# A change to a kernel

A Trainium2 kernel in raw Bass. Each change is traced through the code before it is run; then its result is given, and at the end why.

## The inputs

The reference program's inputs, by name, type and shape:

~~~text
x: float32 [8, 512, 512]
ctx_2048: float32 [8, 64, 512]
mask_BxS2_ik0: int32 [8, 64]
g_xattn: float32 [1]
g_ffn: float32 [1]
L0_xattn_Wq: float32 [512, 512]
L0_xattn_bq: float32 [512]
L0_xattn_Wk: float32 [512, 512]
L0_xattn_bk: float32 [512]
L0_xattn_Wv: float32 [512, 512]
L0_xattn_bv: float32 [512]
L0_xattn_Wo: float32 [512, 512]
L0_xattn_bo: float32 [512]
L0_xattn_ln_gamma: float32 [512]
L0_xattn_ln_beta: float32 [512]
L0_xattn_residual_scale: float32 []
L0_ffn_gate_w: float32 [2048, 512]
L0_ffn_gate_b: float32 [2048]
L0_ffn_val_w: float32 [2048, 512]
L0_ffn_val_b: float32 [2048]
L0_ffn_out_w: float32 [512, 2048]
L0_ffn_out_b: float32 [512]
~~~

## The kernel

This version passes the check below. Parts that the changes do not touch are left out, as marked.

~~~python
import math
from contextlib import ExitStack
import concourse.bass as bass
# ... lines 4 to 9 stand in the diff
AX = mybir.AxisListType.X
P = 128
EPS = 1e-5
QMAX = 127.0
# ... lines 14 to 16 left out
RS_MAX = 0.3
CLIP = 50.0
# ... lines 19 to 24 stand in the diff
    def __init__(self, sem, per):
        self.sem, self.per = sem, per
    def count(self, row, n):
        return row * self.per + n
def build(nc, x, ctx_in, mask, g_x, g_f, Wq, bq, Wk, bk, Wv, bv, Wo, bo, ln_g, ln_b, res_scale,
          gate_w, gate_b, val_w, val_b, out_w, out_b, out):
    B, S, D = x.shape
    T = ctx_in.shape[1]
    F = gate_w.shape[0]
    NH = 16
    HD = D // NH
    KC = D // P
    FC = F // P
    NT = S // P
    CW = 512
    NCH = F // CW
    HPC = P // HD
    NPAIR = NH // 2
# ... lines 43 to 46 left out
    with es:
        es.enter_context(nc.allow_non_contiguous_dma(reason="small tables"))
        def sb(name, shape, dt=F32):
            return es.enter_context(nc.sbuf_tensor(name, shape, dt))
        def sem(name):
            return es.enter_context(nc.semaphore(name))
        def per_row(name, per):
            return Signal(sem(name), per)
# ... lines 55 to 57 left out
        wg = ternary[:, 0:KC * F].rearrange("p (k f) -> p k f", k=KC)
        wv = ternary[:, KC * F:2 * KC * F].rearrange("p (k f) -> p k f", k=KC)
        wo2 = ternary[:, 2 * KC * F:3 * KC * F].rearrange("p (k d) -> p k d", k=FC)
        setup_area = ternary[:, :].bitcast(F32)
        def area(n):
            return setup_area[:, n * KC * D:(n + 1) * KC * D]
# ... lines 64 to 68 left out
        NA = 12 * KC * D
        arena = sb("arena", [P, NA])
# ... lines 71 to 77 stand in the diff
            both = room(n).bitcast(F16).rearrange("p (two k s) -> p two k s", two=2, k=KC)
            return both[:, 0], both[:, 1]
        cT_hi, cT_lo = high_low(7)
        hT_hi, hT_lo = high_low(8)
        resid = room(9).rearrange("p (t d) -> p t d", t=NT)
        xa = room(10)[:, 0:2 * D].rearrange("p (t d) -> p t d", t=2)
        xres = room(10)[:, 2 * D:].rearrange("p (t d) -> p t d", t=2)
        xq32 = room(11)[:, 0:2 * D].rearrange("p (t d) -> p t d", t=2)
# ... lines 86 to 95 stand in the diff
        outb_b = sb("outb_b", [P, D])
        kcur = sb("kcur", [P, KC, 2 * T])
        vcur = sb("vcur", [P, NPAIR, 2 * HD + 2])
        den_inv = sb("den_inv", [P, NT, NH])
        delta = sb("delta", [P, D])
        x1 = sb("x1", [P, D])
        x1c = sb("x1c", [P, D])
        xqT = sb("xqT", [P, 2, KC, P], F16)
        hidT = sb("hidT", [P, FC, P], F16)
        eye = sb("eye", [P, P])
        eye16 = sb("eye16", [P, P], F16)
# ... lines 107 to 125 left out
        wrec = sb("wrec", [P, 3])
        deq = sb("deq", [P, 3])
        round_c = sb("round_c", [P, 2])
        minus_half = sb("minus_half", [P, 1])
        stats = sb("stats", [P, NT, 3, 6])
        mv = sb("mv", [P, NT, 3, 2])
        var_e = sb("var_e", [P, 3, NT])
        rstd = sb("rstd", [P, 3, NT])
# ... lines 134 to 136 left out
        xr = sb("xr", [P, NT])
        xscale = sb("xscale", [P, NT])
        dgs = sb("dgs", [P, NT])
        dvs = sb("dvs", [P, NT])
        hmax = sb("hmax", [P, NT, 2])
# ... lines 142 to 146 left out
        bank = [psum[:, i * CW:(i + 1) * CW] for i in range(8)]
        psG, psV, psA = bank[0:2], bank[2:4], bank[4:6]
        psT, psO = bank[6], bank[7]
        psPV = psum[:, 4 * CW:6 * CW].rearrange("p (j n) -> p j n", j=NPAIR)
        def half(b):
            return b[:, :].bitcast(F16)
        def low(ap):
            return ap.bitcast(F16).rearrange("p (n two) -> p n two", two=2)[:, :, 0]
        s_tab = sem("tables_loaded")
        s_ctx, s_wk, s_wv, s_wq, s_wo = (sem(f"{n}_loaded") for n in ("ctx", "wk", "wv", "wq", "wo"))
# ... lines 157 to 162 stand in the diff
        s_tanh = sem("tanh_ready")
        s_ctxc = sem("ctx_clean")
# ... lines 165 to 169 left out
        s_wrec = sem("weight_scale_ready")
# ... lines 171 to 174 left out
        s_met_sp, s_met_dve, s_met_pool = (sem(f"{e}_waits_met") for e in ("sync", "vector", "pool"))
# ... lines 176 to 205 left out
        ln_ve = per_row("ln23_var_eps", 2 * NT)
        ln_rs = per_row("ln23_rstd", 2 * NT)
# ... lines 208 to 210 left out
        xc_ready = per_row("x1_centred", NT)
        xm_ready = per_row("x1_max", NT)
# ... lines 213 to 228 stand in the diff
        hs_ready = per_row("hidden_scales", NT)
        hq_ready = per_row("hidden_rounded", NT * 2)
        hid_tr = per_row("hidden_transposed", NT * 2)
        hidT_ready = per_row("hidT_ready", NT * 2)
# ... lines 233 to 235 left out
        def wait(eng, signal, row, n):
            value = signal.count(row, n)
            if isinstance(value, int) and value <= 0:
                return
            eng.wait_ge(signal.sem, value)
        def wait_alone(eng, met, signal, row, n):
            wait(eng, signal, row, n)
            eng.sem_inc(met, 1)
        block = es.enter_context(nc.Block())
        def ahead(row, t, n):
            return row + (t + n) // NT, (t + n) % NT
# ... lines 247 to 255 left out
        SETUP_BANKS = 6
        @block.sync
        def _(sp):
            def bcast(ap, n):
                return ap.rearrange("(a n) -> a n", a=1).to_broadcast([P, n])
            sp.dma_start(blocks(ctx_raw), ctx_in.rearrange("b t d -> (b t) d")
                         .rearrange("(r p) n -> p r n", p=P)).then_inc(s_ctx, 16)
            for dst, src, s in ((wk_raw, Wk, s_wk), (wv_raw, Wv, s_wv), (wq_raw, Wq, s_wq), (wo_raw, Wo, s_wo)):
                sp.dma_start(blocks(dst), src.rearrange("(r p) n -> p r n", p=P)).then_inc(s, 16)
            tables = [(bq_c[:, :], bq.rearrange("(m p) -> p m", p=P)),
                      (bk_c[:, :], bk.rearrange("(m p) -> p m", p=P)),
                      (mask_i[0:T, :], mask.rearrange("b t -> t b")),
                      (mask_i[T:P, :], mask.rearrange("b t -> t b")),
                      (gates[:, 0:1], bcast(g_x, 1)), (gates[:, 1:2], bcast(g_f, 1)),
# ... lines 270 to 277 stand in the diff
            sp.dma_start(gate_raw.rearrange("p (r n) -> p r n", n=D),
# ... lines 279 to 284 stand in the diff
            sp.wait_ge(s_wtr, W_GROUPS)
# ... lines 286 to 291 stand in the diff
                wait_alone(sp, s_met_sp, x1_ready, last, u + 1)
                sp.dma_start(xres[:, t % 2, :], x[row, t * P:(t + 1) * P, :]).then_inc(xt_loaded[t % 2].sem, 16)
            def body(b, prev, ffn, att, pre):
                a, c = b + 1, b + 2
                for t in range(NT):
                    if pre:
                        last, u = ahead(c, t, -2)
                        wait_alone(sp, s_met_sp, h_tr, last, u + 1)
                        sp.dma_start(xa[:, t % 2, :], x[c, t * P:(t + 1) * P, :]).then_inc(xa_loaded[t % 2].sem, 16)
                    if t < 2 and ffn:
                        residual_x(b, t + 2)
                    if t >= 2 and att:
                        residual_x(a, t - 2)
                    if t == 0 and att:
                        wait_alone(sp, s_met_sp, sc_done, a - 1, NPAIR)
                        for i in range(HPC):
                            sp.dma_start(kcur[HD * i:HD * (i + 1), :, (i % 2) * T:(i % 2 + 1) * T],
                                         kT_dram[HD * i:HD * (i + 1), :, a, :]).then_inc(kv_loaded.sem, 16)
                        wait_alone(sp, s_met_sp, pv_done, a - 1, NT)
                        for e in range(2):
# ... lines 312 to 319 stand in the diff
            rows(sp, body)
            for t in range(NT):
                wait(sp, y_stored[t], B - 1, 16)
        @block.gpsimd
        def _(pool):
            G = nc.gpsimd
            G.memset(eye[:], 0.0).then_inc(s_eye, 1)
            pool.wait_ge(s_eye, 1)
# ... lines 328 to 334 stand in the diff
            pool.wait_ge(s_zero, 1)
            for e in range(2):
                G.memset(vcur[e * T:(e + 1) * T, :, 2 * HD + e:2 * HD + e + 1], 1.0).then_inc(s_zero, 1)
            pool.wait_ge(s_zero, 3)
            for n in range(3):
# ... lines 340 to 345 stand in the diff
                G.tensor_tensor(xres[:, t % 2, :], xres[:, t % 2, :], beta_b[:], ALU.add).then_inc(xres_ready.sem, 1)
                for k in range(2):
                    wait(pool, ln_ve, row, 2 * t + k + 1)
                    G.tensor_tensor(rstd[:, 1 + k, t:t + 1], var_e[:, 1 + k, t:t + 1], minus_half[:],
# ... lines 350 to 355 stand in the diff
                wait(pool, y_stored[t], row - 1, 16)
                G.tensor_tensor(resid[:, t, :], x1[:], outb_b[:], ALU.add).then_inc(res_ready.sem, 1)
            def body(b, prev, ffn, att, pre):
                a, c = b + 1, b + 2
                if att:
                    wait(pool, p_ready, a - 1, NPAIR)
                    G.tensor_copy(scur[:, 0:1], att_scale[:, bass.ds(a, 1)])
                    G.tensor_copy(scur[:, 1:2], att_bias[:, bass.ds(a, 1)]).then_inc(mask_set.sem, 1)
                for t in range(NT):
                    if (ffn and t < NT - 1) or (att and t == NT - 1):
                        update(*ahead(b, t, 1))
                    if pre:
# ... lines 368 to 380 stand in the diff
            A = nc.scalar
            act.wait_ge(s_tab, 16 * N_TABLES)
            A.activation(tanh_x[:], gates[:, 0:1], ACT.Tanh)
            A.activation(tanh_f[:], gates[:, 1:2], ACT.Tanh).then_inc(s_tanh, 1)
            for n, raw in enumerate((gate_raw, val_raw, out_raw)):
                act.wait_ge(s_wrec, n + 1)
                for c in range(W_CHUNKS):
                    cols = raw[:, c * F:(c + 1) * F]
                    A.activation(cols, cols, ACT.Identity, scale=wrec[:, n:n + 1],
# ... lines 390 to 411 stand in the diff
                                 bias=shift1[:, t:t + 1]).then_inc(h_ready.sem, 1)
                def h_high(t):
                    wait(act, h_tr, c, t + 1)
                    A.copy(hT_hi[:, :, t * P:(t + 1) * P],
                           psA[1].rearrange("p (k n) -> p k n", k=KC)).then_inc(hi_ready.sem, 1)
                def query(m):
                    wait(act, q_done, a, m + 1)
                    A.activation(qT[:, m, :], psA[(m + 1) % 2][:], ACT.Identity, scale=down_q[:, 0:1],
                                 bias=bq_c[:, m:m + 1]).then_inc(qT_ready.sem, 1)
                def exps(js):
                    for j in js:
                        wait(act, sc_done, a, j + 1)
                        A.activation(probs[:, j, :], psA[(j + 1) % 2][:], ACT.Exp, scale=scur[:, 0:1],
                                     bias=scur[:, 1:2]).then_inc(p_ready.sem, 1)
                def c_high(t):
                    wait(act, c_tr, a, t + 1)
                    if t == 0:
                        wait(act, wo_done, b, NT)
# ... lines 430 to 465 stand in the diff
        def _(dve):
            V = nc.vector
            step = [0]
            def then(ins):
                step[0] += 1
                ins.then_inc(s_step, 1)
                dve.wait_ge(s_step, step[0])
            V.memset(ones[:], 1.0)
            V.memset(round_c[:, 0:1], ROUND)
# ... lines 475 to 485 left out
            dve.wait_ge(s_tab, 16 * N_TABLES)
# ... lines 487 to 530 left out
            then(V.tensor_tensor(rs_down[:], amax[:, 1:2], amax[:, 2:3], ALU.mult))
            then(V.tensor_tensor(rs_down[:], rs_down[:], rs[:], ALU.mult))
            then(V.tensor_scalar(v_all, area(2), up[:, 2:3], None, ALU.mult))
            V.memset(stats[:], 0.0).then_inc(s_kv, 2)
            for n, raw in enumerate((gate_raw, val_raw, out_raw)):
                dve.wait_ge(s_wt[n], 16)
                then(V.tensor_reduce(wsum[:, n, :], raw.rearrange("p (r n) -> p r n", r=16), AX, ALU.add,
                                     apply_absolute_value=True))
                V.tensor_reduce(wsum1[:, n:n + 1], wsum[:, n, :], AX, ALU.add).then_inc(s_wsum, 1)
# ... lines 540 to 545 stand in the diff
                for c in range(W_CHUNKS):
                    dve.wait_ge(s_wround, W_CHUNKS * n + c + 1)
                    cols = raw[:, c * F:(c + 1) * F]
                    V.tensor_scalar(cols, cols, ROUND + 1.0, ROUND - 1.0, ALU.min, ALU.max).then_inc(s_wclip, 1)
                if n == 0:
                    dve.wait_ge(s_kvd, 32)
                for g in range(W_GROUPS):
                    dve.wait_ge(s_wtr, W_GROUPS * n + g + 1)
                    src = half(bank[g % SETUP_BANKS])
                    V.tensor_scalar(ternary[:, (n * W_GROUPS + g) * 1024:(n * W_GROUPS + g + 1) * 1024], src,
# ... lines 556 to 585 stand in the diff
                    wait(dve, res_ready, row, t + 1)
                    V.scalar_tensor_tensor(out=resid[:, t, :], in0=psO[:], scalar=oscale[:, t:t + 1],
# ... lines 588 to 593 stand in the diff
                    n = 2 * t + k + 1
                    V.bn_stats(stats[:, t, 1 + k, :], src).then_inc(ln_stat.sem, 1)
# ... lines 596 to 598 left out
                    V.tensor_scalar(var_e[:, 1 + k, t:t + 1], mv[:, t, 1 + k, 1:2], EPS, None,
                                    ALU.add).then_inc(ln_ve.sem, 1)
                def delta_stats(row, t):
                    wait(dve, wo_done, row, t + 1)
                    V.scalar_tensor_tensor(out=delta[:], in0=psA[0][:], scalar=rs_down[:, 0:1], in1=bo_b[:],
                                           op0=ALU.mult, op1=ALU.add).then_inc(d_ready.sem, 1)
                    wait(dve, d_ready, row, t + 1)
                    mean_var(row, t, 0, delta[:])
                def new_x(row, t):
                    V.scalar_tensor_tensor(out=delta[:], in0=delta[:], scalar=mv[:, t, 1, 0:1], in1=gamma_b[:],
                                           op0=ALU.subtract, op1=ALU.mult).then_inc(sd_ready.sem, 1)
                    wait(dve, sd_ready, row, t + 1)
                    wait(dve, ln_rs, row, 2 * t + 1)
                    wait(dve, xres_ready, row, t + 1)
                    last, u = ahead(row, t, -1)
                    wait(dve, res_ready, last, u + 1)
                    V.scalar_tensor_tensor(out=x1[:], in0=delta[:], scalar=rstd[:, 1, t:t + 1], in1=xres[:, t % 2, :],
                                           op0=ALU.mult, op1=ALU.add).then_inc(x1_ready.sem, 1)
                    wait(dve, x1_ready, row, t + 1)
                    mean_var(row, t, 1, x1[:])
# ... lines 619 to 636 left out
                def x_stats(t):
                    wait(dve, xa_loaded[t % 2], c, 16 * (t // 2 + 1))
                    V.bn_stats(stats[:, t, 0, :], xa[:, t % 2, :]).then_inc(st1.sem, 1)
                    wait_alone(dve, s_met_dve, st1, c, t + 1)
                    V.bn_aggr(mv[:, t, 0, :], stats[:, t, 0, :]).then_inc(ag1.sem, 1)
                    wait(dve, ag1, c, t + 1)
                    V.tensor_scalar(var_e[:, 0, t:t + 1], mv[:, t, 0, 1:2], EPS, None, ALU.add).then_inc(ve1.sem, 1)
                def x_shift(t):
                    wait(dve, rs1, c, t + 1)
                    V.scalar_tensor_tensor(out=shift1[:, t:t + 1], in0=mv[:, t, 0, 0:1], scalar=-1.0,
                                           in1=rstd[:, 0, t:t + 1], op0=ALU.mult, op1=ALU.mult).then_inc(sh1.sem, 1)
                def h_low(t):
                    wait(dve, hi_ready, c, t + 1)
                    V.tensor_tensor(hT_lo[:, :, t * P:(t + 1) * P],
                                    psA[1].rearrange("p (k n) -> p k n", k=KC),
                                    hT_hi[:, :, t * P:(t + 1) * P], ALU.subtract).then_inc(lo_ready.sem, 1)
                def bound(i):
                    wait(dve, p_ready, a, 2 * i + 2)
                    both = probs[:, 2 * i:2 * i + 2, :]
                    V.tensor_scalar(both, both, EXP_HI, EXP_LO, ALU.min, ALU.max).then_inc(p_clip.sem, 1)
                def attention_out(t):
                    wait(dve, pv_done, a, t + 1)
                    V.reciprocal(den_inv[:, t, :].rearrange("p (j e) -> p j e", e=2),
                                 psPV[:, :, 2 * HD:2 * HD + 2]).then_inc(den_ready.sem, 1)
                    last, u = ahead(a, t, -2)
                    wait(dve, c_tr, last, u + 1)
                    wait(dve, den_ready, a, t + 1)
                    V.tensor_tensor(c_tok[:, t % 2, :].rearrange("p (j e d) -> p j e d", e=2, d=HD),
                                    psPV[:, :, 0:2 * HD].rearrange("p j (e d) -> p j e d", e=2),
                                    den_inv[:, t, :].rearrange("p (j e a) -> p j e a", e=2, a=1)
                                    .to_broadcast([P, NPAIR, 2, HD]), ALU.mult).then_inc(c_ready.sem, 1)
                def c_low(t):
                    wait(dve, ch_ready, a, t + 1)
                    cols = slice(t * P, (t + 1) * P)
# ... lines 671 to 726 stand in the diff
            M = nc.tensor
            pe.wait_ge(s_eye, 3)
# ... lines 729 to 735 left out
            def transposed(src, k):
                def write(ps):
                    for r in range(KC):
                        ins = M.transpose(ps[:, r * P:(r + 1) * P], blocks(src)[:, r, k * P:(k + 1) * P], eye[:])
# ... lines 740 to 758 left out
            for n, raw in enumerate((gate_raw, val_raw, out_raw)):
                pe.wait_ge(s_wsum, n + 1)
                M.matmul(psO[:, n:n + 1], ones[:], wsum1[:, n:n + 1], start=True, stop=True).then_inc(s_wtot, 1)
                pe.wait_ge(s_wclip, W_CHUNKS * (n + 1))
                codes = low(raw)
                for g in range(W_GROUPS):
                    done = W_GROUPS * n + g
                    if done >= W_GROUPS * n + SETUP_BANKS:
                        pe.wait_ge(s_wcopy, done - SETUP_BANKS + 1)
                    elif n:
                        pe.wait_ge(s_wcopy, W_GROUPS * n)
                    for i in range(8):
                        if n < 2:
                            k, r = g // 2, 8 * (g % 2) + i
                            src = codes[:, r * D + k * P:r * D + (k + 1) * P]
                        else:
                            k, r = 2 * g + i // KC, i % KC
                            src = codes[:, r * F + k * P:r * F + (k + 1) * P]
                        ins = M.transpose(half(bank[g % SETUP_BANKS])[:, i * P:(i + 1) * P], src, eye16[:])
                    ins.then_inc(s_wtr, 1)
            pe.wait_ge(s_wcopy, 3 * W_GROUPS)
            def body(b, prev, ffn, att, pre):
# ... lines 781 to 800 stand in the diff
                    wait(pe, hq_ready, row, 2 * t + h + 1)
                    if h == 0:
                        last, u = ahead(row, t, -1)
                        wait(pe, y_ready, last, u + 1)
                    else:
                        wait(pe, hidT_ready, row, 2 * t + 1)
                    for i in range(FC // 2):
                        k = h * FC // 2 + i
                        ins = M.transpose(half(psO)[:, i * P:(i + 1) * P], codes[:, k * P:(k + 1) * P], eye16[:])
                    ins.then_inc(hid_tr.sem, 1)
                def down(row, t):
                    wait(pe, hidT_ready, row, 2 * t + 2)
                    for k in range(FC):
                        ins = M.matmul(psO[:], hidT[:, k, :], wo2[:, k, :], start=(k == 0), stop=(k == FC - 1))
                    ins.then_inc(o_done.sem, 1)
# ... lines 816 to 819 left out
                def query(m):
                    if m == 0:
                        wait(pe, lo_ready, a, NT)
                    if m == 1:
                        wait(pe, d_ready, b, 2)
                    if m >= 2:
                        wait(pe, qT_ready, a, m - 1)
                    cols = slice(m * P, (m + 1) * P)
                    products(psA[(m + 1) % 2], [(w[:, k, cols], h[:, k, :]) for k in range(KC)
                                                for w, h in ((wq_hi, hT_hi), (wq_hi, hT_lo), (wq_lo, hT_hi))]
                             ).then_inc(q_done.sem, 1)
# ... lines 831 to 843 left out
                def weighted(t):
                    if t == 0:
                        wait(pe, d_ready, b, NT)
                        if pre:
                            wait(pe, lo_ready, c, 2)
                        wait(pe, p_clip, a, NPAIR // 2)
                    else:
                        wait(pe, c_ready, a, t)
                    for j in range(NPAIR):
                        ins = M.matmul(psPV[:, j, 0:2 * HD + 2], probs[:, j, t * P:(t + 1) * P], vcur[:, j, :],
                                       start=True, stop=True)
                    ins.then_inc(pv_done.sem, 1)
                def c_transpose(t):
                    wait(pe, c_ready, a, t + 1)
                    if t:
                        wait(pe, cl_ready, a, t)
                    else:
                        wait(pe, xqT_ready, b, NT - 1)
                    for k in range(KC):
                        ins = M.transpose(psT[:, k * P:(k + 1) * P], c_tok[:, t % 2, k * P:(k + 1) * P], eye[:])
                    ins.then_inc(c_tr.sem, 1)
# ... lines 865 to 871 left out
                def h_transpose(t):
                    wait(pe, h_ready, c, t + 1)
                    for k in range(KC):
                        ins = M.transpose(psA[1][:, k * P:(k + 1) * P], xa[:, t % 2, k * P:(k + 1) * P], eye[:])
                    ins.then_inc(h_tr.sem, 1)
                for t in range(NT):
                    nxt, last = ahead(b, t, 1), ahead(b, t, -1)
                    update = att if t == NT - 1 else ffn
                    finish = prev if t == 0 else ffn
                    if update:
                        if t == 1 and att:
                            wait(pe, qT_ready, a, KC)
                        if t == 2 and att:
                            wait(pe, p_ready, a, NPAIR)
                        if t == 3:
# ... lines 887 to 905 stand in the diff
                        if att and t == 0:
                            wait(pe, qT_ready, a, KC)
                        if att and t == 1:
                            wait(pe, p_ready, a, NPAIR)
                        if att and t == 2:
                            wait(pe, c_ready, a, NT)
                        h_transpose(t)
                    if update:
                        if att and t == 2:
                            wait(pe, cl_ready, a, NT)
                        xq_transpose(*nxt)
# ... lines 917 to 923 stand in the diff
        'L0_xattn_bk', 'L0_xattn_Wv', 'L0_xattn_bv', 'L0_xattn_Wo', 'L0_xattn_bo', 'L0_xattn_ln_gamma',
# ... lines 925 to 940 left out
~~~

## The check

Each version is built for the chip and then run in the instruction-level simulator with its race detector on. The run must end, and the outputs must be finite and agree with the reference within bounds. A version can fail by a data race, a semaphore race, a deadlock, NaN or inf, wrong values, a read of memory that it has not written, or a refusal by the build. The simulator fills memory that was never written with NaN and refuses most reads of bytes that still belong to an earlier tile.

## Change 1, to the kernel above

~~~diff
--- before.py
+++ after.py
@@ -4,6 +4,7 @@
 from concourse import mybir
 F32 = mybir.dt.float32
 F16 = mybir.dt.float16
+BF16 = mybir.dt.bfloat16
 I32 = mybir.dt.int32
 ALU = mybir.AluOpType
 ACT = mybir.ActivationFunctionType
@@ -19,6 +20,9 @@
 HALF = 1536.0
 TOP = 16384.0
 TINY = 1e-30
+PARTS = 3
+GROUP = 32
+GROUP_OF_PART = (0, 2, 3)
 EXP_HI, EXP_LO = math.exp(CLIP), math.exp(-CLIP)
 ROUND = 12582912.0 + 0x6600
 class Signal:
@@ -71,7 +75,6 @@
         def room(n, k=1):
             return arena[:, n * KC * D:(n + k) * KC * D]
         gs = room(0, 2).rearrange("p (t f) -> p t f", t=2)
-        vs = room(2, 2).rearrange("p (t f) -> p t f", t=2)
         probs = room(4, 2).rearrange("p (j s) -> p j s", j=NPAIR)
         qT = room(6).rearrange("p (k s) -> p k s", k=KC)
         def high_low(n):
@@ -86,10 +89,16 @@
         c_tok = room(11)[:, 2 * D:].rearrange("p (t d) -> p t d", t=2)
         gate_raw, val_raw, out_raw = room(0, 4), room(4, 4), room(0, 4)
         wq_raw, wo_raw = room(8), room(9)
+        bias_left = room(10, 2)
         nan_a, nan_b = area(3), area(4)
         wq_hi, wq_lo, wo_hi, wo_lo = (sb(n, [P, KC, D], F16) for n in ("wq_hi", "wq_lo", "wo_hi", "wo_lo"))
-        gate_bias = sb("gate_bias", [P, F])
-        val_bias = sb("val_bias", [P, F])
+        bias_parts = sb("bias_parts", [P, 2 * F], BF16)
+        inv_cols = sb("inv_cols", [P, 2, 2, P], BF16)
+        inv_rows = sb("inv_rows", [P, 2, 2, P], BF16)
+        inv = sb("inv", [P, 2, 2])
+        inv_deq = sb("inv_deq", [P, 2])
+        ones_p = sb("ones_p", [P, 2, P // GROUP])
+        eye_b16 = sb("eye_b16", [P, P], BF16)
         bo_b = sb("bo_b", [P, D])
         gamma_b = sb("gamma_b", [P, D])
         beta_b = sb("beta_b", [P, D])
@@ -157,6 +166,8 @@
         s_wt = [sem(f"{n}_loaded") for n in ("gate_w", "val_w", "out_w")]
         s_eye = sem("eye_ready")
         s_zero = sem("blocks_zeroed")
+        s_bias0, s_bias = sem("bias_space_zeroed"), sem("biases_loaded")
+        s_bpart = sem("bias_part_step")
         s_step = sem("vector_setup_step")
         s_pe = sem("setup_product")
         s_free = sem("setup_product_copied")
@@ -213,16 +224,17 @@
         xg_ready = per_row("x_gamma", NT)
         xr_ready = per_row("x_gamma_inverse", NT)
         xs_ready = per_row("x_scales", NT)
+        iv_ready = per_row("inverse_scales", NT)
+        iv_part = per_row("inverse_scale_part", NT * PARTS)
+        iv_left = per_row("inverse_scale_left", NT * (PARTS - 1))
         xq_ready = per_row("x_rounded", NT)
         res_ready = per_row("resid_ready", NT)
         xq_tr = per_row("xq_transposed", NT)
         xqT_ready = per_row("xqT_ready", NT)
         g_done = per_row("gate_product", NT * NCH)
         v_done = per_row("val_product", NT * NCH)
-        g_out = per_row("gate_copied", NT * NCH)
-        v_out = per_row("val_copied", NT * NCH)
-        silu_done = per_row("silu_done", NT * 2)
-        hid_ready = per_row("hidden_ready", NT * 2)
+        silu_done = per_row("silu_done", NT * NCH)
+        hid_ready = per_row("hidden_ready", NT * NCH)
         hm_ready = per_row("hidden_max", NT * 2)
         hg_ready = per_row("hidden_gamma", NT)
         hr_ready = per_row("hidden_gamma_inverse", NT)
@@ -270,8 +282,7 @@
                       (gates[:, 2:3], bcast(res_scale, 1)),
                       (delta[:, :], bcast(bv, D)),
                       (bo_b[:, :], bcast(bo, D)), (gamma_b[:, :], bcast(ln_g, D)),
-                      (beta_b[:, :], bcast(ln_b, D)), (outb_b[:, :], bcast(out_b, D)),
-                      (gate_bias[:, :], bcast(gate_b, F)), (val_bias[:, :], bcast(val_b, F))]
+                      (beta_b[:, :], bcast(ln_b, D)), (outb_b[:, :], bcast(out_b, D))]
             assert len(tables) == N_TABLES
             for dst, src in tables:
                 sp.dma_start(dst, src).then_inc(s_tab, 16)
@@ -279,6 +290,11 @@
                          gate_w.rearrange("(r p) n -> p r n", p=P)).then_inc(s_wt[0], 16)
             sp.dma_start(val_raw.rearrange("p (r n) -> p r n", n=D),
                          val_w.rearrange("(r p) n -> p r n", p=P)).then_inc(s_wt[1], 16)
+            sp.wait_ge(s_bias0, 1)
+            for i in GROUP_OF_PART:
+                for n, src in enumerate((gate_b, val_b)):
+                    sp.dma_start(bias_left[GROUP * i:GROUP * i + PARTS, n * F:(n + 1) * F],
+                                 src.rearrange("(a n) -> a n", a=1).to_broadcast([PARTS, F])).then_inc(s_bias, 16)
             sp.wait_ge(s_kv, 2)
             sp.dma_start(kT_dram.rearrange("p m b t -> p (m b t)"), kT_all).then_inc(s_kvd, 16)
             sp.dma_start(v_dram.rearrange("(r p) n -> p r n", p=P), blocks(v_all)).then_inc(s_kvd, 16)
@@ -286,6 +302,7 @@
             sp.dma_start(out_raw.rearrange("p (r n) -> p r n", n=F),
                          out_w.rearrange("(r p) n -> p r n", p=P)).then_inc(s_wt[2], 16)
             sp.wait_ge(s_kvd, 32)
+            sp.wait_ge(s_bpart, 2 * PARTS)
             sp.wait_ge(s_zero, 3)
             def residual_x(row, t):
                 last, u = ahead(row, t, -2)
@@ -312,8 +329,8 @@
                             src = v_dram.rearrange("(b t) (j e d) -> b t j e d", t=T, e=2, d=HD)
                             sp.dma_start(vcur[e * T:(e + 1) * T, :, e * HD:(e + 1) * HD],
                                          src[a, :, :, e, :]).then_inc(kv_loaded.sem, 16)
-                    if (t < 2 and prev) or (t >= 2 and ffn):
-                        store(*ahead(b, t, -2))
+                    if prev if t == 0 else ffn:
+                        store(*ahead(b, t, -1))
             def store(b, t):
                 wait_alone(sp, s_met_sp, y_ready, b, t + 1)
                 sp.dma_start(out[b, t * P:(t + 1) * P, :], resid[:, t, :]).then_inc(y_stored[t].sem, 16)
@@ -328,7 +345,11 @@
             G.affine_select(out=eye[:], in_=eye[:], compare_op=ALU.not_equal, fill=1.0, base=0,
                             pattern=[[-1, P]], channel_multiplier=1).then_inc(s_eye, 1)
             pool.wait_ge(s_eye, 2)
+            G.tensor_copy(eye_b16[:], eye[:])
             G.tensor_copy(eye16[:], eye[:]).then_inc(s_eye, 1)
+            G.memset(inv_cols[:], 0.0)
+            G.memset(ones_p[:], 1.0)
+            G.memset(bias_left, 0.0).then_inc(s_bias0, 1)
             G.memset(kcur[:], 0.0)
             G.memset(minus_half[:], -0.5)
             G.memset(vcur[:], 0.0).then_inc(s_zero, 1)
@@ -340,6 +361,14 @@
                 pool.wait_ge(s_amax1, n + 1)
                 G.partition_all_reduce(amax[:, n:n + 1], amax1[:, n:n + 1], P,
                                        bass.bass_isa.ReduceOp.max).then_inc(s_amax, 1)
+            pool.wait_ge(s_bias, 16 * 2 * PARTS)
+            for i in range(PARTS):
+                rest = slice(GROUP * GROUP_OF_PART[i], P)
+                G.tensor_copy(bias_parts[rest, :], bias_left[rest, :]).then_inc(s_bpart, 1)
+                pool.wait_ge(s_bpart, 2 * i + 1)
+                G.tensor_tensor(bias_left[rest, :], bias_left[rest, :], bias_parts[rest, :],
+                                ALU.subtract).then_inc(s_bpart, 1)
+                pool.wait_ge(s_bpart, 2 * i + 2)
             pool.wait_ge(s_const, 1)
             def update(row, t):
                 wait(pool, xt_loaded[t % 2], row, 16 * (t // 2 + 1))
@@ -350,6 +379,19 @@
                                     ALU.pow).then_inc(ln_rs.sem, 1)
                 last, u = ahead(row, t, -2)
                 wait_alone(pool, s_met_pool, xq_tr, last, u + 1)
+                wait_alone(pool, s_met_pool, xr_ready, row, t + 1)
+                whole, left = inv[:, 0, :], inv[:, 1, :]
+                G.tensor_scalar(whole, inv_deq[:], xr[:, t:t + 1], None, ALU.mult).then_inc(iv_ready.sem, 1)
+                wait(pool, iv_ready, row, t + 1)
+                for j in range(PARTS):
+                    part = inv_cols[:, t % 2, :, j::GROUP]
+                    src = left if j else whole
+                    G.tensor_tensor(part, ones_p[:], src.rearrange("p (n a) -> p n a", a=1)
+                                    .to_broadcast([P, 2, P // GROUP]), ALU.mult).then_inc(iv_part.sem, 1)
+                    if j < PARTS - 1:
+                        wait(pool, iv_part, row, PARTS * t + j + 1)
+                        G.tensor_tensor(left, src, inv_cols[:, t % 2, :, j], ALU.subtract).then_inc(iv_left.sem, 1)
+                        wait(pool, iv_left, row, (PARTS - 1) * t + j + 1)
                 wait_alone(pool, s_met_pool, xs_ready, row, t + 1)
                 G.tensor_scalar(xq32[:, t % 2, :], x1c[:], xscale[:, t:t + 1], ROUND, ALU.mult,
                                 ALU.add).then_inc(xq_ready.sem, 1)
@@ -368,13 +410,6 @@
                         wait(pool, ve1, c, t + 1)
                         G.tensor_tensor(rstd[:, 0, t:t + 1], var_e[:, 0, t:t + 1], minus_half[:],
                                         ALU.pow).then_inc(rs1.sem, 1)
-                    if ffn:
-                        for h in range(2):
-                            wait(pool, silu_done, b, 2 * t + h + 1)
-                            wait(pool, v_out, b, NCH * t + 2 * h + 2)
-                            cols = slice(h * F // 2, (h + 1) * F // 2)
-                            G.tensor_tensor(vs[:, t % 2, cols], gs[:, t % 2, cols], vs[:, t % 2, cols],
-                                            ALU.mult).then_inc(hid_ready.sem, 1)
             rows(pool, body)
         @block.scalar
         def _(act):
@@ -390,22 +425,23 @@
                                  bias=round_c[:, 0:1]).then_inc(s_wround, 1)
             def body(b, prev, ffn, att, pre):
                 a, c = b + 1, b + 2
-                def silu(t, h):
-                    cols = slice(h * F // 2, (h + 1) * F // 2)
-                    wait(act, g_out, b, NCH * t + 2 * h + 2)
-                    A.activation(gs[:, t % 2, cols], gs[:, t % 2, cols], ACT.Silu).then_inc(silu_done.sem, 1)
+                def silu(t, n):
+                    if n == 0:
+                        last, u = ahead(b, t, -2)
+                        wait(act, hid_tr, last, 2 * u + 2)
+                    wait(act, g_done, b, NCH * t + n + 1)
+                    A.activation(gs[:, t % 2, n * CW:(n + 1) * CW], psG[n % 2], ACT.Silu,
+                                 scale=dgs[:, t:t + 1]).then_inc(silu_done.sem, 1)
                 def quant(row, t):
                     wait(act, hs_ready, row, t + 1)
                     for h in range(2):
                         cols = slice(h * F // 2, (h + 1) * F // 2)
-                        A.activation(gs[:, t % 2, cols], vs[:, t % 2, cols], ACT.Identity,
+                        A.activation(gs[:, t % 2, cols], gs[:, t % 2, cols], ACT.Identity,
                                      scale=hscale[:, t:t + 1], bias=round_c[:, 0:1]).then_inc(hq_ready.sem, 1)
-                def hidden_T(row, t):
-                    for h in range(2):
-                        wait(act, hid_tr, row, 2 * t + h + 1)
-                        A.activation(hidT[:, h * FC // 2:(h + 1) * FC // 2, :].rearrange("p k n -> p (k n)"),
-                                     half(psO), ACT.Identity,
-                                     bias=round_c[:, 1:2]).then_inc(hidT_ready.sem, 1)
+                def hidden_T(row, t, h):
+                    wait(act, hid_tr, row, 2 * t + h + 1)
+                    A.activation(hidT[:, h * FC // 2:(h + 1) * FC // 2, :].rearrange("p k n -> p (k n)"),
+                                 half(psO), ACT.Identity, bias=round_c[:, 1:2]).then_inc(hidT_ready.sem, 1)
                 def norm(t):
                     wait(act, sh1, c, t + 1)
                     A.activation(xa[:, t % 2, :], xa[:, t % 2, :], ACT.Identity, scale=rstd[:, 0, t:t + 1],
@@ -430,36 +466,27 @@
                     A.copy(cT_hi[:, :, t * P:(t + 1) * P],
                            psT.rearrange("p (k n) -> p k n", k=KC)).then_inc(ch_ready.sem, 1)
                 for t in range(NT):
-                    if att and t == 0:
-                        for m in range(KC - 1):
-                            query(m)
                     last = ahead(b, t, -1)
                     down = prev if t == 0 else ffn
+                    if down:
+                        quant(*last)
+                    for n in range(NCH):
+                        if ffn:
+                            silu(t, n)
+                        if att and t == 0:
+                            query(n)
+                        if att and t == 2 and n:
+                            c_high(n - 1)
+                        if pre and n == 0:
+                            norm(t)
+                        if down and n in (1, 2):
+                            hidden_T(*last, n - 1)
                     if att and t == 1:
                         wait(act, mask_set, a, 1)
-                        exps(range(0, NPAIR // 2))
-                    if down:
-                        quant(*last)
-                    if att and t == 0:
-                        query(KC - 1)
-                    if att and t == 1:
-                        exps(range(NPAIR // 2, NPAIR))
+                        exps(range(NPAIR))
                     if att and t == 2:
-                        c_high(0)
-                    if ffn:
-                        silu(t, 0)
-                    if att and t == 2:
-                        c_high(1)
-                    if down:
-                        hidden_T(*last)
-                    if att and t == 2:
-                        c_high(2)
-                    if ffn:
-                        silu(t, 1)
-                    if att and t == 2:
-                        c_high(3)
+                        c_high(NT - 1)
                     if pre:
-                        norm(t)
                         h_high(t)
             rows(act, body)
         @block.vector
@@ -540,6 +567,9 @@
                 dve.wait_ge(s_wtot, n + 1)
                 then(V.tensor_scalar(wmean[:, n:n + 1], psO[:, n:n + 1], 1.0 / (D * F), QEPS, ALU.mult, ALU.max))
                 V.reciprocal(wrec[:, n:n + 1], wmean[:, n:n + 1]).then_inc(s_wrec, 1)
+                if n < 2:
+                    dve.wait_ge(s_wrec, n + 1)
+                    V.tensor_scalar(inv_deq[:, n:n + 1], wrec[:, n:n + 1], QMAX, None, ALU.mult)
                 then(V.tensor_scalar(deq[:, n:n + 1], wmean[:, n:n + 1], 1.0 / QMAX, None, ALU.mult))
                 if n == 2:
                     then(V.tensor_tensor(deq[:, 2:3], deq[:, 2:3], tanh_f[:], ALU.mult))
@@ -556,30 +586,25 @@
                                     -HALF, None, ALU.add).then_inc(s_wcopy, 1)
             def body(b, prev, ffn, att, pre):
                 a, c = b + 1, b + 2
-                def gate_val(t, n):
-                    cols = slice(n * CW, (n + 1) * CW)
-                    count = NCH * t + n + 1
-                    if n == 0:
-                        last, u = ahead(b, t, -2)
-                        wait(dve, hid_tr, last, 2 * u + 2)
-                    wait(dve, g_done, b, count)
-                    V.scalar_tensor_tensor(out=gs[:, t % 2, cols], in0=psG[n % 2][:], scalar=dgs[:, t:t + 1],
-                                           in1=gate_bias[:, cols], op0=ALU.mult, op1=ALU.add).then_inc(g_out.sem, 1)
-                    wait(dve, v_done, b, count)
-                    V.scalar_tensor_tensor(out=vs[:, t % 2, cols], in0=psV[n % 2][:], scalar=dvs[:, t:t + 1],
-                                           in1=val_bias[:, cols], op0=ALU.mult, op1=ALU.add).then_inc(v_out.sem, 1)
-                def hidden_scale(row, t):
-                    for h in range(2):
-                        wait(dve, hid_ready, row, 2 * t + h + 1)
-                        V.tensor_reduce(hmax[:, t, h:h + 1], vs[:, t % 2, h * F // 2:(h + 1) * F // 2], AX, ALU.max,
+                def hidden(t, n):
+                    part = gs[:, t % 2, n * CW:(n + 1) * CW]
+                    wait(dve, v_done, b, NCH * t + n + 1)
+                    wait(dve, silu_done, b, NCH * t + n + 1)
+                    V.scalar_tensor_tensor(out=part, in0=psV[n % 2], scalar=dvs[:, t:t + 1], in1=part,
+                                           op0=ALU.mult, op1=ALU.mult).then_inc(hid_ready.sem, 1)
+                    if n % 2:
+                        h = n // 2
+                        wait(dve, hid_ready, b, NCH * t + n + 1)
+                        V.tensor_reduce(hmax[:, t, h:h + 1], gs[:, t % 2, h * F // 2:(h + 1) * F // 2], AX, ALU.max,
                                         apply_absolute_value=True).then_inc(hm_ready.sem, 1)
-                    wait(dve, hm_ready, row, 2 * t + 2)
+                def hidden_scale(t):
+                    wait(dve, hm_ready, b, 2 * t + 2)
                     V.tensor_scalar(hg[:, t:t + 1], hmax[:, t, 0:1], hmax[:, t, 1:2], QEPS, ALU.max,
                                     ALU.max).then_inc(hg_ready.sem, 1)
-                    wait(dve, hg_ready, row, t + 1)
+                    wait(dve, hg_ready, b, t + 1)
                     V.reciprocal(hr[:, t:t + 1], hg[:, t:t + 1]).then_inc(hr_ready.sem, 1)
                     V.tensor_scalar(oscale[:, t:t + 1], hg[:, t:t + 1], deq[:, 2:3], None, ALU.mult)
-                    wait(dve, hr_ready, row, t + 1)
+                    wait(dve, hr_ready, b, t + 1)
                     V.tensor_scalar(hscale[:, t:t + 1], hr[:, t:t + 1], QMAX, None, ALU.mult).then_inc(hs_ready.sem, 1)
                 def result(row, t):
                     wait(dve, o_done, row, t + 1)
@@ -588,6 +613,7 @@
                                            in1=resid[:, t, :], op0=ALU.mult, op1=ALU.add).then_inc(y_ready.sem, 1)
                 def xq_T(row, t):
                     wait(dve, xq_tr, row, t + 1)
+                    V.tensor_copy(inv_rows[:, t % 2, :, :].rearrange("p n t -> p (n t)"), psT[:, 2 * P:])
                     V.tensor_scalar(xqT[:, t % 2, :, :].rearrange("p k n -> p (k n)"), half(psT)[:, 0:D], -HALF, None,
                                     ALU.add).then_inc(xqT_ready.sem, 1)
                 def mean_var(row, t, k, src):
@@ -671,56 +697,41 @@
                     V.tensor_tensor(cT_lo[:, :, cols], psT.rearrange("p (k n) -> p k n", k=KC), cT_hi[:, :, cols],
                                     ALU.subtract).then_inc(cl_ready.sem, 1)
                 for t in range(NT):
-                    nxt, last, older = (ahead(b, t, n) for n in (1, -1, -2))
+                    nxt, last = ahead(b, t, 1), ahead(b, t, -1)
                     update = att if t == NT - 1 else ffn
-                    scale = prev if t == 0 else ffn
-                    done = prev if t < 2 else ffn
-                    out_now = att and t == 2
+                    down = prev if t == 0 else ffn
                     if update:
                         delta_stats(*nxt)
+                    for n in range(NCH):
+                        if att and t == 2:
+                            attention_out(n)
+                        if ffn:
+                            hidden(t, n)
+                        if att and t == 2 and n:
+                            c_low(n - 1)
+                        if n == 0:
+                            if pre:
+                                x_stats(t)
+                            if update:
+                                new_x(*nxt)
+                        if n == 1:
+                            if pre:
+                                x_shift(t)
+                            if update:
+                                input_scale(*nxt)
                     if ffn:
-                        gate_val(t, 0)
-                    if out_now:
-                        attention_out(0)
-                    if done:
-                        result(*older)
-                    if update:
-                        new_x(*nxt)
-                    if scale:
-                        hidden_scale(*last)
-                    if ffn:
-                        gate_val(t, 1)
-                    if out_now:
-                        c_low(0)
-                        attention_out(1)
-                    if update:
-                        input_scale(*nxt)
-                    if ffn:
-                        gate_val(t, 2)
-                    if out_now:
-                        c_low(1)
-                        attention_out(2)
-                    if att and t == 1:
-                        bound(0)
-                        bound(1)
+                        hidden_scale(t)
+                    if att and t == 2:
+                        c_low(NT - 1)
                     if pre:
-                        x_stats(t)
-                    if ffn:
-                        gate_val(t, 3)
-                    if out_now:
-                        c_low(2)
-                        attention_out(3)
-                    if pre:
-                        x_shift(t)
-                    if att and t == 1:
-                        bound(2)
-                        bound(3)
-                    if out_now:
-                        c_low(3)
+                        h_low(t)
                     if update:
                         xq_T(*nxt)
-                    if pre:
-                        h_low(t)
+                    if att and t == 1:
+                        for i in range(NPAIR // 2):
+                            bound(i)
+                    if down:
+                        result(*last)
             rows(dve, body)
         @block.tensor
         def _(pe):
@@ -781,20 +792,26 @@
                 a, c = b + 1, b + 2
                 def gate_val(t, i):
                     n = NCH * t + i + 1
+                    cols = slice(i * CW, (i + 1) * CW)
                     if i == 0:
                         wait(pe, xqT_ready, b, t + 1)
-                    for ps, w, done, used in ((psG[i % 2], wg, g_done, g_out), (psV[i % 2], wv, v_done, v_out)):
+                    for m, (ps, w, done, used) in enumerate(((psG[i % 2], wg, g_done, silu_done),
+                                                             (psV[i % 2], wv, v_done, hid_ready))):
                         if n > 2:
                             wait(pe, used, b, n - 2)
                         for k in range(KC):
-                            ins = M.matmul(ps[:], xqT[:, t % 2, k, :], w[:, k, i * CW:(i + 1) * CW],
-                                           start=(k == 0), stop=(k == KC - 1))
-                        ins.then_inc(done.sem, 1)
+                            M.matmul(ps[:], xqT[:, t % 2, k, :], w[:, k, cols], start=(k == 0), stop=False)
+                        M.matmul(ps[:], inv_rows[:, t % 2, m, :], bias_parts[:, m * F + i * CW:m * F + (i + 1) * CW],
+                                 start=False, stop=True).then_inc(done.sem, 1)
                 def xq_transpose(row, t):
                     wait(pe, xq_ready, row, t + 1)
                     codes = low(xq32[:, t % 2, :])
                     for k in range(KC):
-                        ins = M.transpose(half(psT)[:, k * P:(k + 1) * P], codes[:, k * P:(k + 1) * P], eye16[:])
+                        M.transpose(half(psT)[:, k * P:(k + 1) * P], codes[:, k * P:(k + 1) * P], eye16[:])
+                    wait(pe, iv_part, row, PARTS * (t + 1))
+                    for m in range(2):
+                        ins = M.matmul(psT[:, (2 + m) * P:(3 + m) * P], inv_cols[:, t % 2, m, :], eye_b16[:],
+                                       start=True, stop=True)
                     ins.then_inc(xq_tr.sem, 1)
                 def hidden_transpose(row, t, h):
                     codes = low(gs[:, t % 2, :])
@@ -887,19 +904,19 @@
                             wait(pe, c_ready, a, NT)
                         project(*nxt)
                     for i in range(NCH):
+                        if att and t == 2:
+                            weighted(i)
+                            if i:
+                                c_transpose(i - 1)
                         if ffn:
                             gate_val(t, i)
                         if att and t == 0:
                             query(i)
-                        if att and t == 1:
-                            scores(2 * i)
-                            scores(2 * i + 1)
-                        if att and t == 2:
-                            weighted(i)
-                            if i:
-                                c_transpose(i - 1)
-                        if finish and i >= 2:
-                            hidden_transpose(*last, i - 2)
+                        if finish and i in (1, 2):
+                            hidden_transpose(*last, i - 1)
+                    if att and t == 1:
+                        for j in range(NPAIR):
+                            scores(j)
                     if att and t == 2:
                         c_transpose(NT - 1)
                     if pre:
@@ -917,7 +934,7 @@
                     if finish:
                         down(*last)
             rows(pe, body)
-N_TABLES = 14
+N_TABLES = 12
 W_CHUNKS = 4
 W_GROUPS = 8
 _INS = ['x', 'ctx_2048', 'mask_BxS2_ik0', 'g_xattn', 'g_ffn', 'L0_xattn_Wq', 'L0_xattn_bq', 'L0_xattn_Wk',
~~~

### Trace

1. Hunks in order.
- Constants: `BF16`, `PARTS`, `GROUP`, `GROUP_OF_PART` added.
- Buffers: `vs` (rooms 2-3) goes. `bias_left` takes rooms 10-11. `gate_bias` and `val_bias` go; `bias_parts`, `inv_cols`, `inv_rows`, `inv`, `inv_deq`, `ones_p`, `eye_b16` come.
- Semaphores: `s_bias0`, `s_bias`, `s_bpart`, `iv_*` added; `g_out`, `v_out` removed; `silu_done` and `hid_ready` become NT*NCH per row.
- sync: two tables fewer, six bias DMAs, a wait on `s_bpart`, stores one tile back instead of two.
- gpsimd: memsets, the bias split, the inverse split inside `update`; the hidden product removed.
- scalar: `silu` per chunk straight from psG; new order.
- vector: `hidden` per chunk from psV, `inv_deq`, `inv_rows` copied from psT; new order.
- tensor: a ninth-style extra product per group for the bias, two products into psT, new order. `N_TABLES` 14 to 12.

2. Shapes and space. Half indexing and `2 * h + 2` against NCH give NCH=4, F=2048; `psT` holds D f32 columns with KC=4, D=512; NT=4. Removed: 16384 bytes per partition of biases. Added: 8192+1024+1024+16+8+32+256 bytes. Usage falls. The `tables` list now has twelve entries, matching `N_TABLES`.

3. Is the bias split right, and ordered? `G.memset(bias_left, 0.0).then_inc(s_bias0, 1)` precedes `sp.wait_ge(s_bias0, 1)`. Six DMAs add 96; the pool waits `16 * 2 * PARTS` = 96, the full total. Partitions 0-2, 64-66 and 96-98 hold the bias. Trip 0 splits 0..127, trip 1 64..127, trip 2 96..127, with `s_bpart` waited at 1,2,3,4,5,6. Rows 32-63 stay zero. SP waits `s_bpart` 6 before its first load of x into room 10. Closed.

4. Is the inverse correct? `inv_deq` is `wrec`*127 and `xr` is the inverse of x gamma; `whole` is their product. For j=0,1,2, columns j, 32+j, 64+j, 96+j receive a bf16 part, the residue going to `left`. The pool's waits run to 3*3+2=11 of 12 for `iv_part` and 2*3+2=8 for `iv_left`. `inv_cols[:, t % 2]` is rewritten only after `xq_tr` of tile t-2, whose increment sits on the last product reading it. `inv_deq` is a DVE write ahead of a DVE `then`, long before the pool's `xr_ready` wait. Closed.

5. Do the products into psT harm the transposes? The f16 transposes fill f32 columns 0..255; the new products fill 256..511 with `start=True`. The Trainium skill, on PSUM, says that `first_mm` clears bits of the bank, not data, and nothing accumulates here. `V.tensor_copy(inv_rows...)` precedes the instruction that increments `xqT_ready`, and the VectorE queue is FIFO; `gate_val` waits `xqT_ready`. The bias product continues with `start=False` in the same 512 columns as its group. Closed.

6. Is psG or psV overwritten early? Chunk n waits `silu_done` and `hid_ready` at n-2. For n=1,2 of a new row there is no wait, but `xqT_ready(b, 1)` comes from `xq_T` at t=3 of the row before, after `hidden(3, 3)`, which waited `silu_done` 16. Closed.

7. Does `gs` get reused early? `silu(t, 0)` waits `hid_tr` of tile t-2 to 2u+2. PE issues both halves of that tile during iteration t-1. ACT runs `quant(last)` first, on `hs_ready` from `hidden_scale` in the previous DVE iteration. At i=2, PE's second half waits `hidT_ready` from ACT's `hidden_T(last, 0)` at n=1, which needs `silu(t, 1)` only, already fed by `gate_val(t, 1)`. No cycle there.

8. Does the new DVE order agree with the pool's order? New DVE code at n=1: `if pre: x_shift(t)` and then `if update: input_scale(*nxt)`. `x_shift` begins `wait(dve, rs1, c, t + 1)`. The only printed increment of `rs1` is on the pool, in `if pre:`, after `update(*ahead(b, t, 1))` in the same iteration.

9. What does `update(nxt)` need? It holds `wait_alone(pool, s_met_pool, xr_ready, row, t + 1)` and then `wait_alone(pool, s_met_pool, xs_ready, row, t + 1)`. The lines that produce those signals (619 to 636) are left out. They lie between the end of `new_x` and `x_stats`, where `input_scale` is defined, and the names `x_gamma_inverse` and `x_scales` are its results. Could `new_x` produce them? Its printed body ends with the mean and variance of x1; the scales require the centred, normalised x1, and `input_scale` is the stage for that.

10. Run by hand. Take the first body with att and pre, ffn false: b=-1, a=0, c=1, needing at least two rows. At t=0..2, `update` is false on both engines, so the pool goes directly to `ve1` and `rs1`; `x_shift` passes. At t=3, `update` is att, nxt = (0, 0).
- DVE: `delta_stats(0,0)`, n=0: `x_stats(3)` raises `ve1`(1, 4), then `new_x(0,0)`. That gets `ln_rs` and `xres_ready` from the first part of the pool's `update`. n=1: `x_shift(3)` waits `rs1`(1, 4).
- Pool: `update(0,0)` has given `xres_ready` and `ln_rs` and stands at `xr_ready`(0, 1).
- `xr_ready`(0, 1) comes from `input_scale(0,0)`, behind `x_shift(3)` on DVE. `rs1`(1, 4) comes behind `update(0,0)` on the pool.
Neither queue can move past its wait.

11. Was the cycle absent before? The removed order had `input_scale(*nxt)` after `gate_val(t, 1)` and `x_shift(t)` only after `gate_val(t, 3)`. There `update` finished, then `rs1`, then `x_shift`. The new order swaps the two, and the pool's order is unchanged. In a steady body with ffn, att and pre the same cycle would appear already at t=0, with nxt = (b, 1).

12. Can other engines break it? `rs1` and `xr_ready` each have one producer, and both queues are in order, so ACT, PE and SP cannot supply them. The cycle does not depend on timing.

13. Remaining places. `store(*ahead(b, t, -1))` waits `y_ready`, given by `result(*last)` at the end of the DVE iteration; SP has its loads before that in the same trip. `weighted(0)` at t=2 needs `p_clip` 4, given by `bound` at the end of t=1. `exps` at t=1 needs `scores`, issued after PE's chunk loop. These close.

14. Weighing. Arithmetic, space, bias loading and bank reuse hold. One fault is certain on every schedule once a body has both pre and update: DVE at `rs1`, pool at `xr_ready`. The residual doubt is whether the left-out `input_scale` really produces `xr_ready`/`xs_ready`. The forecast is a deadlock.

Verdict before the run: it deadlocks (chance of passing: 4 in 100).

### Result

The version deadlocked.

~~~text
DeadlockException: Deadlock detected!
simulate(): machine quiescent with 57 timeline(s) still parked — deadlock:
  core 0 I-1047: parked on SemWait { wait: SyncWait { sync_type: semaphore, id: 144, ant_name: Some("ln1_shift"), wait_mode: sem_ge_imm, wait_value: Some(7), wait_reg: None }, receive_overhead_ns: 8 }
  core 0 I-121: parked on SemWait { wait: SyncWait { sync_type: semaphore, id: 146, ant_name: Some("h_transposed"), wait_mode: sem_ge_imm, wait_value: Some(7), wait_reg: None }, receive_overhead_ns: 0 }
  core 0 I-1934: parked on SemWait { wait: SyncWait { sync_type: semaphore, id: 158, ant_name: Some("cT_high_ready"), wait_mode: sem_ge_imm, wait_value: Some(1), wait_reg: None }, receive_overhead_ns: 7 }
[cut]
~~~

## Trying a fix

The printed part, cut after three waits, shows `ln1_shift` at 7, `h_transposed` at 7 and `cT_high_ready` at 1. With four tiles a row, 7 is row 1, tile 2, so b=-1, t=2. ACT stands in `norm(2)` at n=0, ahead of `c_high(0)`; DVE stands in `c_low(0)` at n=1, ahead of `x_shift(2)`. Each waits for the other. The new `if pre and n == 0: norm(t)` set this off; with ffn it also closes through `silu(t, 1)` and `hidden(t, 1)`. `norm` has to follow the chunk work and still precede `h_high`, so it belongs after the loop. The cycle of steps 8 to 12 lies one tile later, at t=3; there `input_scale(*nxt)`, the likely source of `xr_ready`, has to precede `x_shift(t)`.

~~~diff
--- before.py
+++ after.py
@@ -478,6 +478,4 @@
                         if att and t == 2 and n:
                             c_high(n - 1)
-                        if pre and n == 0:
-                            norm(t)
                         if down and n in (1, 2):
                             hidden_T(*last, n - 1)
@@ -488,4 +486,5 @@
                         c_high(NT - 1)
                     if pre:
+                        norm(t)
                         h_high(t)
             rows(act, body)
@@ -716,8 +715,8 @@
                                 new_x(*nxt)
                         if n == 1:
+                            if update:
+                                input_scale(*nxt)
                             if pre:
                                 x_shift(t)
-                            if update:
-                                input_scale(*nxt)
                     if ffn:
                         hidden_scale(t)
~~~

ACT now serves `c_high`, `silu` and `hidden_T` before it waits for `sh1`, and PE needs `h_ready` only after its chunks. DVE raises the input scales before it waits for `rs1`, so the pool can finish `update`. At t=1 `exps` precedes `norm`, matching `scores` before `h_transpose`. No count or buffer changes. The risk is a fault hidden behind this early stop, such as a race or wrong values in the bias products, or a wait in left-out lines. Chance of passing: 85 in 100.

The patched version passed the check.

The run confirms that the patched version ends without deadlock and agrees with the reference; it was not run on a chip. The patch cures the fault but gives up `norm` inside the chunk loop. "has to follow the chunk work" and "has to precede" say too much: an earlier `x_shift(t)`, with `rs1` raised before the pool's `xr_ready` wait, would also serve. The swap, resting on left-out lines, was not tested alone.

## Why change 1 failed

Each engine's stream is held at its own wait, as the code shows, and the Trainium skill gives ScalarE and VectorE strict FIFO queues, so a chip would hang too. Before the change, scalar issued `norm(t)` after every `c_high`, and vector issued `input_scale(*nxt)` before `x_shift(t)`. The second order matters only if the left-out `input_scale` raises `xr_ready` or `xs_ready`; the failing run did not reach that place.

The trace in hindsight. The outcome was right, but by a wrong cause: steps 8 to 12 found a later cycle between vector and pool, most likely a second fault, which the failing run never met and the patched version lacks.

Step 10 is false: "`x_shift` passes" does not hold at t=2, where vector stops at `c_low(0)` before `x_shift(2)`, so the waits that it then plays out at t=3 are not reached. Step 11 is false where it says that in a steady body the same cycle would appear already at t=0: scalar waits in `norm(0)` ahead of `silu(0, 1)`, so vector stops at `hidden(0, 1)` before `x_shift(0)`. Step 14 is false where it calls the fault between vector and pool certain "on every schedule": the scalar cycle stops vector first, so t=3 is never reached. Step 1's "ninth-style extra product" is false: with KC=4 it is the fifth. Step 7 is false where it says that `hidden_T(last, 0)` at n=1 "needs `silu(t, 1)` only": with `pre`, `norm(t)` stands ahead of it at n=0, and at t=2 with `att` so does `c_high(0)`.

Step 13 left `norm` against `c_high` and `c_low` untested. Step 9 rested on left-out lines; the runs leave that doubt open, since the patched version mends both places at once.

To carry over. When calls are reordered on several in-order engines at once, lay the queues side by side for every trip, the special ones included, and follow each wait to the call that feeds it and to the calls ahead of that one. No such chain, through two queues or more, may lead back to the wait where it began. Finding one cycle does not show that it is the first one met.
